# A change to a kernel

A Trainium2 kernel in raw Bass. Each change is traced through the code before it is run; then its result is given, and at the end why.

## The inputs

From the reference program:

~~~python
kernel_name = 'mk_rec_standalone_d1_rec_r8_21c91a'
~~~

The reference program's inputs, by name, type and shape:

~~~text
r_dense: float32 [512, 13]
r_sparse_idx: int32 [512, 26]
L0_rec_emb_tables: float32 [26, 12500, 64]
L0_rec_dw1: float32 [13, 64]
L0_rec_db1: float32 [64]
L0_rec_dw2: float32 [64, 64]
L0_rec_db2: float32 [64]
L0_rec_ow1: float32 [2079, 512]
L0_rec_ob1: float32 [512]
L0_rec_ow2: float32 [512, 256]
L0_rec_ob2: float32 [256]
L0_rec_ow3: float32 [256, 128]
L0_rec_ob3: float32 [128]
L0_rec_ow4: float32 [128, 1]
L0_rec_ob4: float32 [1]
~~~

## The kernel

This version passes the check below.

~~~python
from contextlib import ExitStack
import concourse.bass as bass
from concourse import mybir
B = 512
NF = 26
V = 12500
D = 64
ND = 13
NE = NF + 1
H1, H2, H3 = 512, 256, 128
P = 128
TILES = B // P
FIELD_CHUNKS = NF // 2
QUAD = 32
SLOTS = 7
QUAD_SLOTS = [6, 6, 7, 7]
PLACES = 4 * SLOTS
DENSE_PLACE = SLOTS - 1
IDLE_PLACE = 2 * SLOTS - 1
SPARSE_PLACES = [SLOTS * q + s for q in range(4) for s in range(QUAD_SLOTS[q])]
ONES_ROW = PLACES
CHUNKS = FIELD_CHUNKS + SLOTS
W_FIRST = 4
W_GROUP = 2
W_GROUPS = CHUNKS // W_GROUP
W_RING = 5
FREE_AT = {0: 4, 8: 8, 16: 12, 24: 13}
HALF = P // 2
GRPS = HALF // 4
AHEAD = 5
LAG = 3
LEFT = range(FIELD_CHUNKS - LAG, FIELD_CHUNKS)
FIRST, LAST = 0, TILES - 1
DENSE_X, DENSE_W1, DENSE_W2, DENSE_B1, DENSE_B2 = 0, B, B + D, B + 2 * D, B + 2 * D + 1
DENSE_COLS = B + 2 * D + 2
IDENT, OW2, OW3 = 0, P, P + 4 * H2
OW4 = OW3 + 2 * H3
OB2, OB3, OB4 = OW4 + 1, OW4 + 3, OW4 + 4
SMALL_COLS = OW4 + 5
F32 = mybir.dt.float32
F32R = mybir.dt.float32r
I32 = mybir.dt.int32
ACT = mybir.ActivationFunctionType
ALU = mybir.AluOpType
def build(nc, idx, tables, dense_pack, small_pack, w1, out):
    with ExitStack() as ctx:
        def sb(name, shape, dt=F32):
            return ctx.enter_context(nc.sbuf_tensor(name, shape, dt))
        def ps(name, shape):
            return ctx.enter_context(nc.psum_tensor(name, shape, F32))
        def sem(name):
            return ctx.enter_context(nc.semaphore(name))
        idx_raw = sb("idx_raw", [P, TILES, NF], I32)
        idx_wrap = sb("idx_wrap", [P, TILES, NF], I32)
        idx_pos = sb("idx_pos", [P, TILES, NF], I32)
        idx_lim = sb("idx_lim", [P, TILES, NF], I32)
        table_base = sb("table_base", [P, TILES, NF], I32)
        rows = sb("rows", [P, TILES, NF], I32)
        tile_rows = sb("tile_rows", [P, 2, NF], I32)
        gathered = sb("gathered", [P, NF, D])
        dense_sb = sb("dense_sb", [D, DENSE_COLS])
        small = sb("small", [P, SMALL_COLS])
        dense_h = sb("dense_h", [D, B])
        dense_emb = sb("dense_emb", [D, B])
        w_raw = sb("w_raw", [P, W_RING, W_GROUP, H1])
        w_hi = sb("w_hi", [P, CHUNKS, H1], F32R)
        w_lo = sb("w_lo", [P, CHUNKS, H1], F32R)
        emb = sb("emb", [P, PLACES, P])
        x_hi = sb("x_hi", [P, FIELD_CHUNKS, P], F32R)
        x_lo = sb("x_lo", [P, FIELD_CHUNKS, P], F32R)
        pairs = sb("pairs", [P, SLOTS, P])
        p_hi = sb("p_hi", [P, SLOTS, P], F32R)
        p_lo = sb("p_lo", [P, SLOTS, P], F32R)
        z1 = sb("z1", [P, H1])
        z1t = sb("z1t", [P, H1 // P, P])
        z2t = sb("z2t", [P, H2 // P, P])
        z3t = sb("z3t", [P, P])
        y = sb("y", [1, B])
        ident = small[:, IDENT:IDENT + P]
        ow2 = small[:, OW2:OW2 + 4 * H2].rearrange("p (k n) -> p k n", k=4)
        ow3 = small[:, OW3:OW3 + 2 * H3].rearrange("p (k n) -> p k n", k=2)
        ow4 = small[:, OW4:OW4 + 1]
        turned = [ps(f"turned{i}", [P, 512]) for i in range(2)]
        acc = ps("acc", [P, H1])
        inter = [ps(f"inter{i}", [P, 512]) for i in range(2)]
        bank_a, bank_b = (ps(f"bank_{x}", [P, 512]) for x in "ab")
        dense_mm1, dense_mm2 = bank_a[0:D, :], bank_b[0:D, :]
        z1_turned = [bank_a[:, 0:2 * P], bank_b[:, 0:2 * P]]
        z2_ps = [bank_a[:, 0:P], bank_b[:, 0:P]]
        z3_ps = bank_a[:, 0:P]
        y_ps = bank_b[0:1, 0:P]
        idx_in = sem("idx_in")
        base_made = sem("base_made")
        idx_step = sem("idx_step")
        rows_ready = sem("rows_ready")
        rows_done = sem("rows_done")
        dense_in = sem("dense_in")
        small_in = sem("small_in")
        w_in = [sem(f"w_in{i}") for i in range(W_RING)]
        w_hi_done = sem("w_hi_done")
        w_lo_done = sem("w_lo_done")
        dense_mm = sem("dense_mm")
        dense_act = sem("dense_act")
        ones_set = sem("ones_set")
        chunk_in = [sem(f"chunk_in{c}") for c in range(FIELD_CHUNKS)]
        chunk_free = sem("chunk_free")
        hi_done = sem("hi_done")
        raw_done = sem("raw_done")
        pool_went_on = sem("pool_went_on")
        pe_went_on = sem("pe_went_on")
        lo_done = sem("lo_done")
        dense_placed = sem("dense_placed")
        inter_done = sem("inter_done")
        moved_act = sem("moved_act")
        moved_dve = sem("moved_dve")
        p_hi_done = sem("p_hi_done")
        p_lo_done = sem("p_lo_done")
        acc_done = sem("acc_done")
        z1_done = sem("z1_done")
        z1_turn = sem("z1_turn")
        z1t_done = sem("z1t_done")
        z2_mm = sem("z2_mm")
        z2_act = sem("z2_act")
        z2_dve = sem("z2_dve")
        z3_mm = sem("z3_mm")
        z3_act = sem("z3_act")
        y_mm = sem("y_mm")
        y_done = sem("y_done")
        y_out = sem("y_out")
        block = ctx.enter_context(nc.Block())
        SPLIT_SLOTS = [(0, 2), (2, 4), (4, SLOTS)]
        PARTS = len(SPLIT_SLOTS)
        def place(s):
            return SPARSE_PLACES[s]
        def move(copy, k, quads):
            for j in quads:
                for q in range(4):
                    top = QUAD_SLOTS[q]
                    src = inter[k][QUAD * j:QUAD * j + PLACES, 0:GRPS * PLACES] \
                        .rearrange("p (n g) -> p n g", g=PLACES)[:, :, SLOTS * q:SLOTS * q + top]
                    dst = pairs[QUAD * q:QUAD * q + PLACES, 0:top, HALF * k:HALF * (k + 1)] \
                        .rearrange("p s (n j) -> p n s j", j=4)[:, :, :, j]
                    last = copy(dst, src)
            return last
        @block.sync
        def _(sp):
            sp.dma_start(idx_raw[:], idx).then_inc(idx_in, 16)
            for g in range(W_GROUPS):
                if g >= W_RING:
                    sp.wait_ge(w_lo_done, g - W_RING + 1)
                sp.dma_start(w_raw[:, g % W_RING], w1[:, g * W_GROUP:(g + 1) * W_GROUP, :]) \
                  .then_inc(w_in[g % W_RING], 16)
            sp.wait_ge(y_done, TILES)
            sp.dma_start(out, y[:]).then_inc(y_out, 16)
            sp.wait_ge(y_out, 16)
        @block.gpsimd
        def _(pool):
            nc.gpsimd.iota(table_base[:], pattern=[[0, TILES], [V, NF]], base=0,
                           channel_multiplier=0).then_inc(base_made, 1)
            with pool.Fori(0, TILES // 2) as pair:
                for half in range(2):
                    t = pair * 2 + half
                    pool.wait_ge(rows_ready, t + 1)
                    for s in range(NF):
                        c = s // 2
                        if s in FREE_AT:
                            pool.wait_ge(chunk_free, t * FIELD_CHUNKS + FREE_AT[s])
                            pool.sem_inc(pool_went_on, 1)
                        pool.indirect_dma_start(
                            out=gathered[:, s, :], out_offset=None, in_=tables,
                            in_offset=bass.IndirectOffsetOnAxis(ap=tile_rows[:, half, s:s + 1], axis=0),
                        ).then_inc(chunk_in[c], 16)
        @block.tensor
        def _(pe):
            pe.sem_inc(chunk_free, FIELD_CHUNKS)
            pe.wait_ge(dense_in, 16)
            nc.tensor.matmul(dense_mm1, dense_sb[0:ND, DENSE_W1:DENSE_W1 + D],
                             dense_sb[0:ND, DENSE_X:DENSE_X + B], start=True, stop=True).then_inc(dense_mm, 1)
            pe.wait_ge(dense_act, 1)
            nc.tensor.matmul(dense_mm2, dense_sb[:, DENSE_W2:DENSE_W2 + D],
                             dense_h[:], start=True, stop=True).then_inc(dense_mm, 1)
            pe.wait_ge(small_in, 16)
            def product(hi, lo, chunk, first=False, last=False):
                nc.tensor.matmul(acc[:], hi, w_hi[:, chunk, :], start=first, stop=False)
                nc.tensor.matmul(acc[:], hi, w_lo[:, chunk, :], start=False, stop=False)
                return nc.tensor.matmul(acc[:], lo, w_hi[:, chunk, :], start=False, stop=last)
            def turn(t, c):
                pe.wait_ge(chunk_in[c], t * 32 + 32)
                if c >= 2:
                    pe.wait_ge(raw_done, t * NF + 2 * (c - 1))
                nc.tensor.transpose(turned[c % 2][:, 0:P], gathered[:, 2 * c:2 * c + 2, :]
                                    .rearrange("p f d -> p (f d)"), ident).then_inc(chunk_free, 1)
            def field_product(t, c):
                if c not in LEFT:
                    pe.wait_ge(lo_done, t * FIELD_CHUNKS + c + 1)
                product(x_hi[:, c, :], x_lo[:, c, :], c, first=(c == 0))
            def interactions(t):
                pe.wait_ge(raw_done, (t + 1) * NF)
                pe.wait_ge(dense_placed, t + 1)
                pe.sem_inc(pe_went_on, 1)
                for b in range(P):
                    k, j, n = b // HALF, b % 4, b % HALF // 4
                    mm = nc.tensor.matmul(inter[k][QUAD * j:QUAD * j + PLACES, n * PLACES:(n + 1) * PLACES],
                                          emb[0:D, :, b], emb[0:D, :, b], start=True, stop=True)
                    if b % HALF == HALF - 1:
                        mm.then_inc(inter_done, 1)
                        if k == 0:
                            pe.wait_ge(lo_done, (t + 1) * FIELD_CHUNKS)
                        for c in [LEFT[:1], LEFT[1:]][k]:
                            field_product(t, c)
            def pair_product(t, part):
                pe.wait_ge(p_lo_done, t * PARTS + part + 1)
                for s in range(*SPLIT_SLOTS[part]):
                    mm = product(p_hi[:, s, :], p_lo[:, s, :], FIELD_CHUNKS + s, last=(s == SLOTS - 1))
                if part == PARTS - 1:
                    mm.then_inc(acc_done, 1)
            def z1_to_features(t):
                for k in range(H1 // P):
                    if k % 2 == 0:
                        pe.wait_ge(z1_done, t * 2 + k // 2 + 1)
                    mm = nc.tensor.transpose(z1_turned[k // 2][:, k % 2 * P:(k % 2 + 1) * P],
                                             z1[:, k * P:(k + 1) * P], ident)
                    if k % 2:
                        mm.then_inc(z1_turn, 1)
            def layer2(t):
                for m in range(H2 // P):
                    for k in range(H1 // P):
                        if m == 0 and k % 2 == 0:
                            pe.wait_ge(z1t_done, t * 2 + k // 2 + 1)
                        mm = nc.tensor.matmul(z2_ps[m], ow2[:, k, m * P:(m + 1) * P],
                                              z1t[:, k, :], start=(k == 0), stop=(k == H1 // P - 1))
                    mm.then_inc(z2_mm, 1)
            def layer3(t):
                pe.wait_ge(z2_act, t + 1)
                nc.tensor.matmul(z3_ps, ow3[:, 0, :], z2t[:, 0, :], start=True, stop=False)
                pe.wait_ge(z2_dve, t + 1)
                nc.tensor.matmul(z3_ps, ow3[:, 1, :], z2t[:, 1, :], start=False, stop=True) \
                  .then_inc(z3_mm, 1)
            def layer4(t):
                pe.wait_ge(z3_act, t + 1)
                nc.tensor.matmul(y_ps, ow4, z3t[:], start=True, stop=True).then_inc(y_mm, 1)
            for c in range(AHEAD):
                turn(0, c)
            for c in range(AHEAD):
                pe.wait_ge(w_lo_done, c // W_GROUP + 1)
                field_product(0, c)
            pe.wait_ge(w_lo_done, W_GROUPS)
            with pe.Fori(0, LAST) as t:
                for c in range(AHEAD, FIELD_CHUNKS):
                    turn(t, c)
                    if AHEAD <= c - LAG:
                        field_product(t, c - LAG)
                interactions(t)
                turn(t + 1, 0)
                turn(t + 1, 1)
                pair_product(t, 0)
                turn(t + 1, 2)
                pair_product(t, 1)
                turn(t + 1, 3)
                pair_product(t, 2)
                z1_to_features(t)
                field_product(t + 1, 0)
                turn(t + 1, 4)
                field_product(t + 1, 1)
                layer2(t)
                field_product(t + 1, 2)
                layer3(t)
                field_product(t + 1, 3)
                layer4(t)
                field_product(t + 1, 4)
            for c in range(AHEAD, FIELD_CHUNKS):
                turn(LAST, c)
                if AHEAD <= c - LAG:
                    field_product(LAST, c - LAG)
            interactions(LAST)
            for part in range(PARTS):
                pair_product(LAST, part)
            z1_to_features(LAST)
            layer2(LAST)
            layer3(LAST)
            layer4(LAST)
        @block.scalar
        def _(act):
            act.dma_start(dense_sb[:], dense_pack).then_inc(dense_in, 16)
            act.dma_start(small[:], small_pack).then_inc(small_in, 16)
            act.wait_ge(dense_mm, 1)
            nc.scalar.activation(dense_h[:], dense_mm1, ACT.Relu,
                                 bias=dense_sb[:, DENSE_B1:DENSE_B1 + 1]).then_inc(dense_act, 1)
            act.wait_ge(dense_mm, 2)
            nc.scalar.activation(dense_emb[:], dense_mm2, ACT.Relu,
                                 bias=dense_sb[:, DENSE_B2:DENSE_B2 + 1]).then_inc(dense_act, 1)
            def weights_hi(g):
                act.wait_ge(w_in[g % W_RING], 16 * (g // W_RING + 1))
                nc.scalar.activation(w_hi[:, g * W_GROUP:(g + 1) * W_GROUP, :], w_raw[:, g % W_RING],
                                     ACT.Copy).then_inc(w_hi_done, 1)
            for g in range(W_FIRST):
                weights_hi(g)
            act.wait_ge(small_in, 16)
            def raw(t, c):
                bank = turned[c % 2]
                act.wait_ge(chunk_free, t * FIELD_CHUNKS + FIELD_CHUNKS + c + 1)
                nc.scalar.activation(emb[:, place(2 * c), :], bank[:, 0:P], ACT.Copy).then_inc(raw_done, 1)
                nc.scalar.activation(emb[0:D, place(2 * c + 1), :], bank[D:P, 0:P], ACT.Copy) \
                  .then_inc(raw_done, 1)
            def moves(t):
                for k in range(2):
                    act.wait_ge(inter_done, t * 2 + k + 1)
                    move(lambda dst, src: nc.scalar.activation(dst, src, ACT.Copy), k, (0, 1)) \
                        .then_inc(moved_act, 1)
                act.wait_ge(moved_act, t * 2 + 2)
                act.wait_ge(moved_dve, t * 2 + 2)
            def pairs_hi(part):
                part = slice(*SPLIT_SLOTS[part])
                nc.scalar.activation(p_hi[:, part, :], pairs[:, part, :], ACT.Copy).then_inc(p_hi_done, 1)
            def z1_relu(t):
                act.wait_ge(acc_done, t + 1)
                for k in range(2):
                    half = slice(k * H1 // 2, (k + 1) * H1 // 2)
                    nc.scalar.activation(z1[:, half], acc[:, half], ACT.Relu).then_inc(z1_done, 1)
            def z2_z3_relu(t):
                act.wait_ge(z2_mm, t * 2 + 1)
                nc.scalar.activation(z2t[:, 0, :], z2_ps[0], ACT.Relu,
                                     bias=small[:, OB2:OB2 + 1]).then_inc(z2_act, 1)
                act.wait_ge(z3_mm, t + 1)
                nc.scalar.activation(z3t[:], z3_ps, ACT.Relu,
                                     bias=small[:, OB3:OB3 + 1]).then_inc(z3_act, 1)
            for c in range(AHEAD):
                raw(0, c)
            for g in range(W_FIRST, W_GROUPS):
                weights_hi(g)
            with act.Fori(0, LAST) as t:
                for c in range(AHEAD, FIELD_CHUNKS):
                    raw(t, c)
                moves(t)
                for part in range(PARTS):
                    pairs_hi(part)
                for c in range(3):
                    raw(t + 1, c)
                z1_relu(t)
                for c in range(3, AHEAD):
                    raw(t + 1, c)
                z2_z3_relu(t)
            for c in range(AHEAD, FIELD_CHUNKS):
                raw(LAST, c)
            moves(LAST)
            for part in range(PARTS):
                pairs_hi(part)
            z1_relu(LAST)
            z2_z3_relu(LAST)
        @block.vector
        def _(dve):
            dve.wait_ge(idx_in, 16)
            def row_numbers(n, tiles, to, done):
                nc.vector.tensor_scalar(idx_wrap[:, tiles, :], idx_raw[:, tiles, :], 0, V, ALU.is_lt, ALU.mult) \
                  .then_inc(idx_step, 1)
                dve.wait_ge(idx_step, n + 1)
                nc.vector.tensor_tensor(idx_pos[:, tiles, :], idx_raw[:, tiles, :], idx_wrap[:, tiles, :],
                                        ALU.add).then_inc(idx_step, 1)
                dve.wait_ge(idx_step, n + 2)
                nc.vector.tensor_scalar(idx_lim[:, tiles, :], idx_pos[:, tiles, :], 0, V - 1, ALU.max, ALU.min) \
                  .then_inc(idx_step, 1)
                dve.wait_ge(idx_step, n + 3)
                dve.wait_ge(base_made, 1)
                nc.vector.tensor_tensor(to, idx_lim[:, tiles, :], table_base[:, tiles, :], ALU.add) \
                  .then_inc(done, 1)
            row_numbers(0, slice(0, 1), tile_rows[:, 0:1, :], rows_ready)
            row_numbers(3, slice(1, TILES), rows[:, 1:TILES, :], rows_done)
            nc.vector.memset(pairs[:], 1.0).then_inc(ones_set, 1)
            nc.vector.memset(emb[:, IDLE_PLACE, :], 0.0).then_inc(ones_set, 1)
            def weights_lo(g):
                dve.wait_ge(w_hi_done, g + 1)
                part = slice(g * W_GROUP, (g + 1) * W_GROUP)
                nc.vector.tensor_tensor(w_lo[:, part, :], w_raw[:, g % W_RING], w_hi[:, part, :],
                                        ALU.subtract).then_inc(w_lo_done, 1)
            for g in range(W_FIRST):
                weights_lo(g)
            dve.wait_ge(dense_act, 2)
            dve.wait_ge(ones_set, 2)
            dve.wait_ge(small_in, 16)
            def dense_place(t):
                tile = bass.ds(t * P, P)
                if t is not FIRST:
                    dve.wait_ge(p_lo_done, t * PARTS)
                nc.vector.tensor_copy(emb[0:D, DENSE_PLACE, :], dense_emb[:, tile])
                nc.vector.tensor_copy(pairs[0:D, SLOTS - 1, :], dense_emb[:, tile]).then_inc(dense_placed, 1)
            def split(t, c):
                x = emb[:, place(2 * c), :]
                dve.wait_ge(raw_done, t * NF + 2 * c + 1)
                nc.vector.tensor_copy(x_hi[:, c, :], x).then_inc(hi_done, 1)
                dve.wait_ge(hi_done, t * FIELD_CHUNKS + c + 1)
                nc.vector.tensor_tensor(x_lo[:, c, :], x, x_hi[:, c, :], ALU.subtract).then_inc(lo_done, 1)
            def moves(t):
                for k in range(2):
                    dve.wait_ge(inter_done, t * 2 + k + 1)
                    move(nc.vector.tensor_copy, k, (2, 3)).then_inc(moved_dve, 1)
            def pairs_lo(t, part):
                dve.wait_ge(p_hi_done, t * PARTS + part + 1)
                part = slice(*SPLIT_SLOTS[part])
                nc.vector.tensor_tensor(p_lo[:, part, :], pairs[:, part, :], p_hi[:, part, :],
                                        ALU.subtract).then_inc(p_lo_done, 1)
            def z1_features(t):
                for k in range(2):
                    dve.wait_ge(z1_turn, t * 2 + k + 1)
                    nc.vector.tensor_copy(z1t[:, 2 * k:2 * k + 2, :],
                                          z1_turned[k].rearrange("p (k b) -> p k b", k=2)).then_inc(z1t_done, 1)
            def z2_and_y(t):
                dve.wait_ge(z2_mm, t * 2 + 2)
                nc.vector.tensor_scalar(z2t[:, 1, :], z2_ps[1], small[:, OB2 + 1:OB2 + 2], 0.0,
                                        ALU.add, ALU.max).then_inc(z2_dve, 1)
                dve.wait_ge(y_mm, t + 1)
                nc.vector.tensor_scalar(y[:, bass.ds(t * P, P)], y_ps, small[0:1, OB4:OB4 + 1], None,
                                        ALU.add).then_inc(y_done, 1)
            dense_place(FIRST)
            for c in range(AHEAD):
                split(0, c)
            for g in range(W_FIRST, W_GROUPS):
                weights_lo(g)
            dve.wait_ge(rows_done, 1)
            with dve.Fori(0, LAST) as t:
                nc.vector.tensor_copy(tile_rows[:, bass.ds((t + 1) % 2, 1), :], rows[:, bass.ds(t + 1, 1), :]) \
                  .then_inc(rows_ready, 1)
                for c in range(AHEAD, FIELD_CHUNKS):
                    split(t, c)
                moves(t)
                for part in range(PARTS):
                    pairs_lo(t, part)
                dense_place(t + 1)
                for c in range(3):
                    split(t + 1, c)
                z1_features(t)
                for c in range(3, AHEAD):
                    split(t + 1, c)
                z2_and_y(t)
            for c in range(AHEAD, FIELD_CHUNKS):
                split(LAST, c)
            moves(LAST)
            for part in range(PARTS):
                pairs_lo(LAST, part)
            z1_features(LAST)
            z2_and_y(LAST)
def lay_out(inputs):
    import numpy as np
    def given(name):
        return np.asarray(inputs[name])
    ow1 = given("L0_rec_ow1")
    w1 = np.zeros((P, CHUNKS, H1), ow1.dtype)
    fields = ow1[D:NE * D].reshape(FIELD_CHUNKS, P, H1)
    w1[:, 0:FIELD_CHUNKS] = fields.transpose(1, 0, 2)
    places = [DENSE_PLACE, *SPARSE_PLACES]
    for g in range(1, NE):
        q, slot = divmod(places[g], SLOTS)
        for f in range(g):
            pair = NE * D + f * NE - f * (f + 1) // 2 + g - f - 1
            w1[QUAD * q + places[f], FIELD_CHUNKS + slot] = ow1[pair]
    w1[0:D, CHUNKS - 1] = ow1[0:D]
    w1[ONES_ROW, FIELD_CHUNKS] = given("L0_rec_ob1")
    dense_pack = np.zeros((D, DENSE_COLS), ow1.dtype)
    dense_pack[0:ND, DENSE_X:DENSE_X + B] = given("r_dense").T
    dense_pack[0:ND, DENSE_W1:DENSE_W1 + D] = given("L0_rec_dw1")
    dense_pack[:, DENSE_W2:DENSE_W2 + D] = given("L0_rec_dw2")
    dense_pack[:, DENSE_B1] = given("L0_rec_db1")
    dense_pack[:, DENSE_B2] = given("L0_rec_db2")
    small = np.zeros((P, SMALL_COLS), ow1.dtype)
    small[:, IDENT:IDENT + P] = np.eye(P, dtype=ow1.dtype)
    small[:, OW2:OW2 + 4 * H2] = given("L0_rec_ow2").reshape(4, P, H2).transpose(1, 0, 2).reshape(P, -1)
    small[:, OW3:OW3 + 2 * H3] = given("L0_rec_ow3").reshape(2, P, H3).transpose(1, 0, 2).reshape(P, -1)
    small[:, OW4:OW4 + 1] = given("L0_rec_ow4")
    small[:, OB2:OB2 + 2] = given("L0_rec_ob2").reshape(2, P).T
    small[:, OB3] = given("L0_rec_ob3")
    small[0, OB4] = given("L0_rec_ob4")[0]
    idx = given("r_sparse_idx").reshape(TILES, P, NF).transpose(1, 0, 2)
    return {
        "idx": np.ascontiguousarray(idx),
        "tables": given("L0_rec_emb_tables").reshape(NF * V, D),
        "dense_pack": dense_pack,
        "small_pack": small,
        "w1": w1,
    }
def kernel(**inputs):
    import concourse.bacc as bacc
    from concourse.bass_utils import run_bass_kernel_spmd
    nc = bacc.Bacc("TRN2", target_bir_lowering=False, num_devices=1)
    arrays = lay_out(inputs)
    args = [nc.dram_tensor(name, a.shape, mybir.dt.from_np(a.dtype), kind="ExternalInput").ap()
            for name, a in arrays.items()]
    out = nc.dram_tensor("out", (1, B), F32, kind="ExternalOutput").ap()
    build(nc, *args, out)
    got = run_bass_kernel_spmd(nc, [arrays], core_ids=[0])
    return got.results[0]["out"].reshape(B, 1)
~~~

## The check

Each version is built for the chip and then run in the instruction-level simulator with its race detector on. The run must end, and the outputs must be finite and agree with the reference within bounds. A version can fail by a data race, a semaphore race, a deadlock, NaN or inf, wrong values, a read of memory that it has not written, or a refusal by the build. The simulator fills memory that was never written with NaN and refuses most reads of bytes that still belong to an earlier tile.

## Change 1, to the kernel above

~~~diff
--- before.py
+++ after.py
@@ -28,8 +28,7 @@
 HALF = P // 2
 GRPS = HALF // 4
 AHEAD = 5
-LAG = 3
-LEFT = range(FIELD_CHUNKS - LAG, FIELD_CHUNKS)
+LAG = 2
 FIRST, LAST = 0, TILES - 1
 DENSE_X, DENSE_W1, DENSE_W2, DENSE_B1, DENSE_B2 = 0, B, B + D, B + 2 * D, B + 2 * D + 1
 DENSE_COLS = B + 2 * D + 2
@@ -83,12 +82,12 @@
         turned = [ps(f"turned{i}", [P, 512]) for i in range(2)]
         acc = ps("acc", [P, H1])
         inter = [ps(f"inter{i}", [P, 512]) for i in range(2)]
-        bank_a, bank_b = (ps(f"bank_{x}", [P, 512]) for x in "ab")
+        bank_a, bank_b, bank_c = (ps(f"bank_{x}", [P, 512]) for x in "abc")
         dense_mm1, dense_mm2 = bank_a[0:D, :], bank_b[0:D, :]
         z1_turned = [bank_a[:, 0:2 * P], bank_b[:, 0:2 * P]]
         z2_ps = [bank_a[:, 0:P], bank_b[:, 0:P]]
-        z3_ps = bank_a[:, 0:P]
-        y_ps = bank_b[0:1, 0:P]
+        z3_ps = bank_c[:, 0:P]
+        y_ps = bank_c[0:1, P:2 * P]
         idx_in = sem("idx_in")
         base_made = sem("base_made")
         idx_step = sem("idx_step")
@@ -191,8 +190,7 @@
                 nc.tensor.transpose(turned[c % 2][:, 0:P], gathered[:, 2 * c:2 * c + 2, :]
                                     .rearrange("p f d -> p (f d)"), ident).then_inc(chunk_free, 1)
             def field_product(t, c):
-                if c not in LEFT:
-                    pe.wait_ge(lo_done, t * FIELD_CHUNKS + c + 1)
+                pe.wait_ge(lo_done, t * FIELD_CHUNKS + c + 1)
                 product(x_hi[:, c, :], x_lo[:, c, :], c, first=(c == 0))
             def interactions(t):
                 pe.wait_ge(raw_done, (t + 1) * NF)
@@ -204,10 +202,6 @@
                                           emb[0:D, :, b], emb[0:D, :, b], start=True, stop=True)
                     if b % HALF == HALF - 1:
                         mm.then_inc(inter_done, 1)
-                        if k == 0:
-                            pe.wait_ge(lo_done, (t + 1) * FIELD_CHUNKS)
-                        for c in [LEFT[:1], LEFT[1:]][k]:
-                            field_product(t, c)
             def pair_product(t, part):
                 pe.wait_ge(p_lo_done, t * PARTS + part + 1)
                 for s in range(*SPLIT_SLOTS[part]):
@@ -245,37 +239,40 @@
                 pe.wait_ge(w_lo_done, c // W_GROUP + 1)
                 field_product(0, c)
             pe.wait_ge(w_lo_done, W_GROUPS)
-            with pe.Fori(0, LAST) as t:
+            def tile(t, first=False, last=False):
                 for c in range(AHEAD, FIELD_CHUNKS):
                     turn(t, c)
-                    if AHEAD <= c - LAG:
+                    if c - LAG >= AHEAD:
                         field_product(t, c - LAG)
+                for c in range(FIELD_CHUNKS - LAG, FIELD_CHUNKS - 1):
+                    field_product(t, c)
                 interactions(t)
-                turn(t + 1, 0)
-                turn(t + 1, 1)
-                pair_product(t, 0)
-                turn(t + 1, 2)
-                pair_product(t, 1)
-                turn(t + 1, 3)
-                pair_product(t, 2)
+                field_product(t, FIELD_CHUNKS - 1)
+                if not first:
+                    layer2(t - 1)
+                for part in range(PARTS):
+                    if not last:
+                        turn(t + 1, part)
+                    pair_product(t, part)
+                if not last:
+                    turn(t + 1, PARTS)
+                if not first:
+                    layer3(t - 1)
                 z1_to_features(t)
-                field_product(t + 1, 0)
-                turn(t + 1, 4)
-                field_product(t + 1, 1)
-                layer2(t)
-                field_product(t + 1, 2)
-                layer3(t)
-                field_product(t + 1, 3)
-                layer4(t)
-                field_product(t + 1, 4)
-            for c in range(AHEAD, FIELD_CHUNKS):
-                turn(LAST, c)
-                if AHEAD <= c - LAG:
-                    field_product(LAST, c - LAG)
-            interactions(LAST)
-            for part in range(PARTS):
-                pair_product(LAST, part)
-            z1_to_features(LAST)
+                if not last:
+                    field_product(t + 1, 0)
+                    for c in range(PARTS + 1, AHEAD):
+                        turn(t + 1, c)
+                    field_product(t + 1, 1)
+                if not first:
+                    layer4(t - 1)
+                if not last:
+                    for c in range(2, AHEAD):
+                        field_product(t + 1, c)
+            tile(FIRST, first=True)
+            with pe.Fori(FIRST + 1, LAST) as t:
+                tile(t)
+            tile(LAST, last=True)
             layer2(LAST)
             layer3(LAST)
             layer4(LAST)
@@ -317,36 +314,41 @@
                 for k in range(2):
                     half = slice(k * H1 // 2, (k + 1) * H1 // 2)
                     nc.scalar.activation(z1[:, half], acc[:, half], ACT.Relu).then_inc(z1_done, 1)
-            def z2_z3_relu(t):
+            def z2_relu(t):
                 act.wait_ge(z2_mm, t * 2 + 1)
                 nc.scalar.activation(z2t[:, 0, :], z2_ps[0], ACT.Relu,
                                      bias=small[:, OB2:OB2 + 1]).then_inc(z2_act, 1)
+            def z3_relu(t):
                 act.wait_ge(z3_mm, t + 1)
                 nc.scalar.activation(z3t[:], z3_ps, ACT.Relu,
                                      bias=small[:, OB3:OB3 + 1]).then_inc(z3_act, 1)
-            for c in range(AHEAD):
-                raw(0, c)
-            for g in range(W_FIRST, W_GROUPS):
-                weights_hi(g)
-            with act.Fori(0, LAST) as t:
+            def tile(t, first=False, last=False):
                 for c in range(AHEAD, FIELD_CHUNKS):
                     raw(t, c)
                 moves(t)
                 for part in range(PARTS):
                     pairs_hi(part)
-                for c in range(3):
-                    raw(t + 1, c)
+                if not first:
+                    z2_relu(t - 1)
+                if not last:
+                    for c in range(PARTS):
+                        raw(t + 1, c)
                 z1_relu(t)
-                for c in range(3, AHEAD):
-                    raw(t + 1, c)
-                z2_z3_relu(t)
-            for c in range(AHEAD, FIELD_CHUNKS):
-                raw(LAST, c)
-            moves(LAST)
-            for part in range(PARTS):
-                pairs_hi(part)
-            z1_relu(LAST)
-            z2_z3_relu(LAST)
+                if not first:
+                    z3_relu(t - 1)
+                if not last:
+                    for c in range(PARTS, AHEAD):
+                        raw(t + 1, c)
+            for c in range(AHEAD):
+                raw(0, c)
+            for g in range(W_FIRST, W_GROUPS):
+                weights_hi(g)
+            tile(FIRST, first=True)
+            with act.Fori(FIRST + 1, LAST) as t:
+                tile(t)
+            tile(LAST, last=True)
+            z2_relu(LAST)
+            z3_relu(LAST)
         @block.vector
         def _(dve):
             dve.wait_ge(idx_in, 16)
@@ -403,41 +405,51 @@
                     dve.wait_ge(z1_turn, t * 2 + k + 1)
                     nc.vector.tensor_copy(z1t[:, 2 * k:2 * k + 2, :],
                                           z1_turned[k].rearrange("p (k b) -> p k b", k=2)).then_inc(z1t_done, 1)
-            def z2_and_y(t):
+            def z2_relu(t):
                 dve.wait_ge(z2_mm, t * 2 + 2)
                 nc.vector.tensor_scalar(z2t[:, 1, :], z2_ps[1], small[:, OB2 + 1:OB2 + 2], 0.0,
                                         ALU.add, ALU.max).then_inc(z2_dve, 1)
+            def outputs(t):
                 dve.wait_ge(y_mm, t + 1)
                 nc.vector.tensor_scalar(y[:, bass.ds(t * P, P)], y_ps, small[0:1, OB4:OB4 + 1], None,
                                         ALU.add).then_inc(y_done, 1)
+            def next_rows(t):
+                nc.vector.tensor_copy(tile_rows[:, bass.ds((t + 1) % 2, 1), :], rows[:, bass.ds(t + 1, 1), :]) \
+                  .then_inc(rows_ready, 1)
+            def tile(t, first=False, last=False):
+                if not last:
+                    next_rows(t)
+                for c in range(AHEAD, FIELD_CHUNKS):
+                    split(t, c)
+                moves(t)
+                for part in range(PARTS):
+                    pairs_lo(t, part)
+                if not first:
+                    z2_relu(t - 1)
+                if not last:
+                    dense_place(t + 1)
+                    for c in range(PARTS):
+                        split(t + 1, c)
+                z1_features(t)
+                if not last:
+                    split(t + 1, PARTS)
+                if not first:
+                    outputs(t - 1)
+                if not last:
+                    for c in range(PARTS + 1, AHEAD):
+                        split(t + 1, c)
             dense_place(FIRST)
             for c in range(AHEAD):
                 split(0, c)
             for g in range(W_FIRST, W_GROUPS):
                 weights_lo(g)
             dve.wait_ge(rows_done, 1)
-            with dve.Fori(0, LAST) as t:
-                nc.vector.tensor_copy(tile_rows[:, bass.ds((t + 1) % 2, 1), :], rows[:, bass.ds(t + 1, 1), :]) \
-                  .then_inc(rows_ready, 1)
-                for c in range(AHEAD, FIELD_CHUNKS):
-                    split(t, c)
-                moves(t)
-                for part in range(PARTS):
-                    pairs_lo(t, part)
-                dense_place(t + 1)
-                for c in range(3):
-                    split(t + 1, c)
-                z1_features(t)
-                for c in range(3, AHEAD):
-                    split(t + 1, c)
-                z2_and_y(t)
-            for c in range(AHEAD, FIELD_CHUNKS):
-                split(LAST, c)
-            moves(LAST)
-            for part in range(PARTS):
-                pairs_lo(LAST, part)
-            z1_features(LAST)
-            z2_and_y(LAST)
+            tile(FIRST, first=True)
+            with dve.Fori(FIRST + 1, LAST) as t:
+                tile(t)
+            tile(LAST, last=True)
+            z2_relu(LAST)
+            outputs(LAST)
 def lay_out(inputs):
     import numpy as np
     def given(name):
~~~

### Trace

1. The hunks in order.
- Constants: `LAG` goes from 3 to 2, and `LEFT` goes.
- PSUM: new `bank_c`; `z3_ps` moves to `bank_c[:, 0:P]`, `y_ps` to `bank_c[0:1, P:2 * P]`.
- `field_product`: always waits on `lo_done`.
- `interactions`: the `lo_done` wait and the three inner field products go.
- PE loop: becomes `tile`; layers 2 to 4 of tile t-1 run inside tile t; touches `bank_a`, `bank_b`, `bank_c`, `acc`, `turned`.
- ACT: `z2_z3_relu` splits into `z2_relu` and `z3_relu`, each one tile late.
- DVE: `z2_and_y` splits into `z2_relu` and `outputs`, each one tile late; `next_rows` is the old copy.

2. PSUM space. The tensors are `turned` (2), `acc`, `inter` (2), `bank_a`, `bank_b` and `bank_c`, each 512 fp32. That is 8 × 2048 = 16384 bytes per partition. The Trainium skill, "PSUM — Partial Sum Buffer", gives eight banks of 2 KiB per partition, so the total fits exactly. `y_ps` starts at partition 0, byte 512, and is 128 columns wide, which is legal inside one bank.

3. Field products. With `LAG = 2`, the loop c = 5..12 issues products 5..10. `range(11, 12)` adds 11, and 12 follows `interactions`. Products 0..4 come from the prologue or from tile t-1. All 13 precede `pair_product(t, 2)`, which carries the stop flag. Product 12 waits for `lo_done >= 13t + 13`, the same value as the removed wait.

4. Does `x_hi[:, 12]` get rewritten too early? `split(t + 1, 12)` needs `raw(t + 1, 12)`, which needs the `chunk_free` increment of `turn(t + 1, 12)`. That turn comes after `field_product(t, 12)` on PE. The same skill page states that matmuls start and complete in program order, so the increment covers the read.

5. Does the start of `acc` for tile t+1 overrun `z1_relu(t)`? `field_product(t + 1, 0)` follows `z1_to_features(t)`, which waits for `z1_done >= 2t + 2`. Both halves of `acc` have been read by then.

6. Deadlock check, tile 1 (`NF` = 26).
- PE: `interactions(1)`, product 12, `layer2(0)` needs `z1t_done >= 2`, given in DVE tile 0.
- `turn(2, 0)`, then `pair_product(1, 0)` needs `p_lo_done >= 4`, which needs only `moves(1)` and `pairs_hi`.
- `turn(2, 2)` needs `raw_done >= 54`, that is `raw(2, 0)`. On ACT it sits behind `z2_relu(0)`, which needs `z2_mm >= 1`, already issued.
- `turn(2, 3)` needs 56, `raw(2, 1)`, which needs only `turn(2, 1)`.
- `layer3(0)` needs `z2_act >= 1` and `z2_dve >= 1`. DVE reaches `z2_relu(0)` after `pairs_lo(1, 2)`.
- `z1_to_features(1)` needs `z1_relu(1)`, behind `raw(2, 2)`, whose turn is already issued.
- `turn(2, 4)` needs 58, `raw(2, 2)`. `layer4(0)` needs `z3_relu(0)`, which needs `z3_mm >= 1`.
- DVE `split(2, 3)` needs `raw(2, 3)`, behind `z3_relu(0)`. `outputs(0)` needs `layer4(0)`, which follows products (2, 0) and (2, 1), whose splits are earlier on DVE.
No cycle appears. Tile 0 drops the late layers and tile 3 drops the prefetch. The epilogue brings `y_done` to 4.

7. `bank_a` and `bank_b`.
- `layer2(t - 1)` writes them after the `z1t_done` waits. Its first matmul writes `bank_a` after `z1t_done >= 2(t-1) + 1`, which is the copy out of `bank_a`. It writes `bank_b` at m = 1, after the wait for 2(t-1) + 2.
- `z1_to_features(t)` overwrites both after `layer3(t - 1)`, which waits on `z2_act` and `z2_dve`, so the readers of `z2_ps` are finished.
- In the epilogue `layer2(3)` waits for `z1t_done` 7 and 8 in the same way.

8. SBUF buffers with a late reader.
- `z1t`: read by `layer2(t - 1)`, rewritten by `z1_features(t)` after `z1_turn`, which later PE instructions increment.
- `z2t`: `z2_relu(t)` waits on `z2_mm` of `layer2(t)`, which is after `layer3(t - 1)`.
- `z3t`: `z3_relu(t)` waits on `z3_mm` of `layer3(t)`, which is after `layer4(t - 1)`.
- `z1`: `z1_relu(t + 1)` waits on `acc_done`, which is after the transposes of tile t.
Each rewrite is behind an engine-attached increment that follows the read.

9. `emb` against `interactions(t)`. `raw(t + 1, 0)` follows `moves(t)` with `inter_done >= 2t + 2`. `dense_place(t + 1)` follows the DVE `moves(t)` and waits for `p_lo_done >= 3t + 3`. `inter` for tile t+1 is written after `pair_product(t, 2)` has waited on `p_lo_done`, which is downstream of `moved_act` and `moved_dve`.

10. `bank_c` in the loop. It has two writers, `layer3` (columns 0..127) and `layer4` (columns 128..255, partition 0). It has two readers, ACT `z3_relu` and DVE `outputs`. All four touch quadrant 0.
- `layer4(t - 1)` waits for `z3_act >= t`, so it follows the ACT read.
- Does `layer3(t)` follow the DVE read in `outputs(t - 1)`? For t = 1, `outputs(0)` runs in DVE tile 1, and `layer3(1)` in PE tile 2 waits for `z2_dve >= 2`. That comes from `z2_relu(1)` in DVE tile 2, after several waits on the DVE's own `hi_done`. t = 2 is ordered in the same way through tile 3.
- Each group opens with `start=True` and closes before the other begins, so the written-bits are sound.

11. `bank_c` at the end. DVE tile 3 ends with `z1_features(3)` and `outputs(2)`, then come `z2_relu(3)` and `outputs(3)`.
- `outputs(2)` waits for `y_mm >= 3`, reads `y_ps` and increments `y_done`.
- `z2_relu(3)` waits for `z2_mm >= 8` and increments `z2_dve` to 4.
- The first matmul of `layer3(LAST)` has one wait before it, `pe.wait_ge(z2_act, t + 1)`, value 4. The `z2_dve >= 4` wait comes only before the second matmul.

12. Correction to step 10, since step 11 shows that the `z2_dve` wait covers only the second matmul. In the loop the first matmul of `layer3(t)` is still ordered, by another line. `pair_product(t + 1, 2)` precedes it and waits on `p_lo_done` from DVE tile t+1, which is later than `outputs(t - 1)` and than the `hi_done` waits.

13. Does any such line stand before the first matmul of `layer3(3)`? The PE waits since `pair_product(3, 2)` are `z2_act`, `z2_dve >= 3`, `z1_done`, `z3_act >= 3`, `z1t_done >= 7` and 8, and `z2_act >= 4`. The latest DVE event among them is `z1_features(3)`, which precedes `outputs(2)`. ACT's `z2_relu(3)` waits only on `z2_mm >= 7`, a PE increment. No PE line waits on `y_done`. So the PE write to `bank_c[:, 0:128]` and the DVE read of `bank_c[0:1, 128:256]` have no order between them. The same skill page states that a different address in the same bank and quadrant still collides. In the passing code `y_ps` lay in `bank_b` and `z3_ps` in `bank_a`, so this pair is new.

14. Weighing. Space fits, no deadlock was found, and the sums are complete. The missing order in step 13 holds on every schedule as a matter of semaphores, though the bytes are disjoint and `outputs(2)` probably finishes well before the matmul in time. A detector that tracks by bank should report it; one that tracks bytes would let the version pass. The forecast is a PSUM bank conflict on `bank_c` between `outputs(2)` and `layer3(LAST)`.

Verdict before the run: it fails with a data race (chance of passing: 27 in 100).

### Result

The version failed with a data race.

~~~text
PsumBankConflict: PSUM bank conflict (core 0): PE WRITE(bank_c) and the earlier DVE READ(bank_c) both use PSUM bank 7, partitions 0-31, and nothing orders them: the earlier instruction is DVE instruction #225 and engine PE is only synchronized with DVE instructions through #224.
Prior Instruction I-1892 : DVE TensorScalarPtr wait:S[y_mm]>=3 out=[dt.float32@y_set+256:[[512, 1], [1, 128]]] in=[dt.float32@bank_c_set+128:[[512, 1], [1, 128]], dt.float32@small_set+1412:[[1413, 1], [1, 1]]] op0=AluOpType.add reverse0=False op1=AluOpType.bypass reverse1=False apply_transpose=False is_tensor_scalar_addr=False is_scalar_tensor_tensor=False is_tensor_tensor_scan=False negate_second_output=False  update:S[y_done]++1
Current Instruction I-1183 :  PE Matmult wait:S[z2_act]>=4 out=[dt.float32@bank_c_set:[[512, 128], [1, 128]]] in=[dt.float32@z2t_set:[[256, 128], [1, 128]], dt.float32@small_set+1152:[[1413, 128], [1, 128]]] start_tensor_calc=True stop_tensor_calc=False tile_size=(128, 128) tile_position=(0, 0) 
~~~

## Trying a fix

Step 13 found it: DVE #225, waiting on `y_mm>=3`, is the read in `outputs(2)`; the PE matmul waiting on `z2_act>=4` opens `layer3(LAST)`. PE reaches only #224, in `z1_features(3)`. Moving the `z2_dve` wait ahead supplies the missing order without another bank.

~~~diff
--- before.py
+++ after.py
@@ -227,6 +227,6 @@
             def layer3(t):
                 pe.wait_ge(z2_act, t + 1)
+                pe.wait_ge(z2_dve, t + 1)
                 nc.tensor.matmul(z3_ps, ow3[:, 0, :], z2t[:, 0, :], start=True, stop=False)
-                pe.wait_ge(z2_dve, t + 1)
                 nc.tensor.matmul(z3_ps, ow3[:, 1, :], z2t[:, 1, :], start=False, stop=True) \
                   .then_inc(z3_mm, 1)
~~~

`z2_dve >= 4` comes from `z2_relu(3)`, which follows `outputs(2)` on DVE, so both matmuls of `layer3(LAST)` come after the read. The main risk is a deadlock: `outputs(2)` needs `y_mm >= 3`, but `layer4(2)` is issued earlier in PE tile 3, and `z2_relu(3)` needs only `layer2(LAST)`. In the loop the wait already stood one matmul later. No count or space total changes. A later hidden conflict in the tail remains possible but was not found. Chance of passing: 93 in 100.

The patched version passed the check.

The run confirms that waiting for `z2_dve` before both matmuls of `layer3` cures the fault in the simulator; the patched version was not run on a chip. It adds more order than needed: in the loop `p_lo_done` already ordered the first matmul, and at the end an order after `outputs(2)` is enough. It gives up the overlap of that matmul with DVE's `z2_relu`.

## Why change 1 failed

The rule is in the Trainium skill, "PSUM — Partial Sum Buffer": two engines on one bank and 32-partition quadrant collide even at disjoint columns. Before the change `y_ps` in `bank_b` and `z3_ps` in `bank_a` kept this read and this write in different banks. The read of tile t-1 also came before `z1_features(t)` on DVE, so the `z1t_done` waits in `layer2(t)` put it before `layer3(t)`. The change put both views in `bank_c` and moved `outputs(2)` behind `z1_features(3)`, so those waits no longer cover it. On a chip an overlap in time would raise `PSUM_COLLISION` and could corrupt the read; whether the two overlap there is not run.

The trace in hindsight. Step 13 decided it: it listed the PE waits before the first matmul of `layer3(3)` and named the pair that the message reports. Step 10 gave a wrong reason for a loop order that does hold: "`layer3(1)` in PE tile 2 waits for `z2_dve >= 2`". That wait precedes only the second matmul; the first waits for `z2_act >= 2`. The same holds for its claim that t = 2 "is ordered in the same way". Step 12 corrected the reason with `p_lo_done`. The result settles the doubt in step 14: for two engines in PSUM the detector tracks bank and quadrant, not bytes. The patched version, with one wait moved, passes, which agrees with steps 2 to 9 and 12 in the simulator. The trace named no second fault.

To carry over. When two PSUM views used by different engines are put in one bank and quadrant, find the chain of waits that orders every two accesses by different engines there, two reads included, and check the first matmul of a group by itself. Check the peeled last tile separately, because the waits that give the order in the loop may be absent there.
